# A change to a kernel

A Trainium2 kernel in Tile for eight cores. Each change is traced through the code before it is run; then its result is given, and at the end why.

## The inputs

From the reference program:

~~~python
kernel_name = 'mk_adj_resnorm_d4_adj_r2_09accc'
~~~

The reference program's inputs, by name, type and shape, before any split over the cores:

~~~text
x: bfloat16 [16, 512, 128]
adj: bfloat16 [512, 512]
L0_gnn_node_vec1: bfloat16 [512, 10]
L0_gnn_node_vec2: bfloat16 [10, 512]
L0_gnn_W: bfloat16 [896, 128]
L0_gnn_b: bfloat16 [128]
L1_gnn_W1: bfloat16 [256, 128]
L1_gnn_b1: bfloat16 [256]
L1_gnn_g1: bfloat16 [256]
L1_gnn_be1: bfloat16 [256]
L1_gnn_W2: bfloat16 [128, 256]
L1_gnn_b2: bfloat16 [128]
L1_gnn_g2: bfloat16 [128]
L1_gnn_be2: bfloat16 [128]
L2_gnn_Wg0: bfloat16 [128, 128]
L2_gnn_bg0: bfloat16 [128]
L2_gnn_Wg1: bfloat16 [128, 128]
L2_gnn_bg1: bfloat16 [128]
L2_gnn_Wih: bfloat16 [4, 512, 128]
L2_gnn_Whh: bfloat16 [4, 512, 128]
L2_gnn_bih: bfloat16 [4, 512]
L2_gnn_bhh: bfloat16 [4, 512]
L3_gnn_alpha_train: bfloat16 [512]
L3_gnn_w: bfloat16 [128, 128]
L3_gnn_d: bfloat16 [128]
L3_gnn_fc_in_w: bfloat16 [128, 128]
L3_gnn_fc_in_b: bfloat16 [128]
~~~

## The kernel

This version passes the check below.

~~~python
import math
from contextlib import ExitStack
from concourse import mybir
BF = mybir.dt.bfloat16
F32 = mybir.dt.float32
I32 = mybir.dt.int32
ALU = mybir.AluOpType
ACTF = mybir.ActivationFunctionType
AX = mybir.AxisListType
def input_shard_spec():
    return {"x": (("core_a", "core_b", "hbm"), None, None)}
def kernel(tc, ins, outs):
    nc = tc.nc
    out = outs[0]
    GROUPS = [list(range(8))]
    DT = 1.0 / 8.0
    EPS = 1e-5
    S128 = math.sqrt(128.0)
    V, A, P, TE = nc.vector, nc.scalar, nc.gpsimd, nc.tensor
    mm = nc.tensor.matmul
    GATE = [0, 1, 2, 3]
    with ExitStack() as es:
        sb = es.enter_context(tc.sbuf_pool(name="sb", bufs=1))
        wk = es.enter_context(tc.sbuf_pool(name="wk", bufs=2))
        pp = es.enter_context(tc.psum_pool(name="pp", bufs=1))
        es.enter_context(tc.manual_schedule())
        cnt = [0]
        def T(shape, dt, name):
            return sb.tile(shape, dt, name=name)
        def PS(bank, shape=(128, 512), dt=F32):
            cnt[0] += 1
            return pp.tile(list(shape), dt, name="ps%d" % cnt[0], offset=2048 * bank)
        A_sb = T([128, 4, 512], BF, "A_sb")
        xr = T([128, 2, 4, 128], BF, "xr")
        nv1 = T([128, 4, 10], BF, "nv1")
        nv2 = T([10, 512], BF, "nv2")
        W0 = T([128, 7, 128], BF, "W0")
        W1n = T([128, 2, 128], BF, "W1n")
        W2n = T([128, 256], BF, "W2n")
        Wg0 = T([128, 128], BF, "Wg0")
        Wg1 = T([128, 128], BF, "Wg1")
        Wihn = T([128, 4, 4, 128], BF, "Wihn")
        Whhn = T([128, 3, 4, 128], BF, "Whhn")
        w3 = T([128, 128], BF, "w3")
        fc = T([128, 128], BF, "fc")
        alp = T([128, 4], BF, "alp")
        b8 = T([128, 4, 128], BF, "b8")
        cols = T([128, 12], BF, "cols")
        adjv = ins["adj"].rearrange("(p t) m -> p t m", t=4)
        nc.sync.dma_start(out=nv1[:], in_=ins["L0_gnn_node_vec1"].rearrange("(p t) k -> p t k", t=4))
        nc.scalar.dma_start(out=nv2[:], in_=ins["L0_gnn_node_vec2"][:, :])
        nc.scalar.dma_start(out=alp[:], in_=ins["L3_gnn_alpha_train"].rearrange("(p t) -> p t", t=4))
        nc.sync.dma_start(out=A_sb[:, 0:2, :], in_=adjv[:, 0:2, :])
        nc.scalar.dma_start(out=A_sb[:, 2:4, :], in_=adjv[:, 2:4, :])
        nc.sync.dma_start(out=xr[:], in_=ins["x"].rearrange("b (p t) d -> p b t d", t=4))
        nc.scalar.dma_start(out=W0[:], in_=ins["L0_gnn_W"].rearrange("(k d) o -> d k o", d=128))
        A.preload_act_table_set("natural_log_exp_and_others")
        idn = T([128, 128], BF, "idn")
        ones = T([128, 128], BF, "ones")
        nones = T([128, 1], BF, "nones")
        E4 = T([128, 4, 512], BF, "E4")
        onesw = T([128, 512], BF, "onesw")
        V.memset(idn[:], 0.0)
        V.memset(onesw[:], 1.0)
        V.memset(ones[:], 1.0)
        V.memset(E4[:], 0.0)
        V.memset(nones[:], -1.0)
        V.memset(b8[:], 0.0)
        P.affine_select(out=idn[:], in_=idn[:], compare_op=ALU.not_equal, fill=1.0, base=0,
                        pattern=[[-1, 128]], channel_multiplier=1)
        Cm = T([128, 128], BF, "Cm")
        P.tensor_scalar(Cm[:], idn[:], -1.0 / 128.0, None, ALU.add)
        P.affine_select(out=E4[:], in_=E4[:], compare_op=ALU.not_equal, fill=1.0, base=0,
                        pattern=[[1, 4], [-1, 512]], channel_multiplier=4)
        def col(name, j, n=1):
            nc.sync.dma_start(out=cols[:, j:j + n], in_=ins[name][:].rearrange("(c p) -> p c", p=128))
        col("L0_gnn_b", 0)
        nc.sync.dma_start(out=W1n[:], in_=ins["L1_gnn_W1"].rearrange("(c p) d -> p c d", p=128))
        nc.sync.dma_start(out=W2n[:], in_=ins["L1_gnn_W2"][:, :])
        nc.sync.dma_start(out=w3[:], in_=ins["L3_gnn_w"][:, :])
        col("L3_gnn_d", 9)
        nc.sync.dma_start(out=fc[:], in_=ins["L3_gnn_fc_in_w"][:, :])
        col("L1_gnn_g1", 1, 2)
        col("L1_gnn_be1", 3, 2)
        nc.sync.dma_start(out=Wihn[:], in_=ins["L2_gnn_Wih"].rearrange("q (g m) h -> m q g h", g=4))
        col("L3_gnn_fc_in_b", 10)
        col("L1_gnn_g2", 5)
        col("L1_gnn_be2", 6)
        nc.sync.dma_start(out=Wg0[:], in_=ins["L2_gnn_Wg0"][:, :])
        nc.sync.dma_start(out=Wg1[:], in_=ins["L2_gnn_Wg1"][:, :])
        col("L2_gnn_bg0", 7)
        col("L2_gnn_bg1", 8)
        nc.sync.dma_start(out=b8[0:4], in_=ins["L2_gnn_bih"].rearrange("q (g m) -> g q m", g=4))
        nc.sync.dma_start(out=b8[4:8], in_=ins["L2_gnn_bhh"].rearrange("q (g m) -> g q m", g=4))
        nc.sync.dma_start(out=Whhn[:], in_=ins["L2_gnn_Whh"][1:4].rearrange("q (g m) h -> m q g h", g=4))
        b0c, g1c, be1c, g2c, be2c = cols[:, 0:1], cols[:, 1:3], cols[:, 3:5], cols[:, 5:6], cols[:, 6:7]
        bg0c, bg1c, d3c, fcbc = cols[:, 7:8], cols[:, 8:9], cols[:, 9:10], cols[:, 10:11]
        def bc(ap, n=128):
            return ap.to_broadcast([128, n])
        def rep4(ap, k=4):
            return ap.unsqueeze(1).to_broadcast([ap.shape[0], k, 128])
        def rb(ap):
            return ap.unsqueeze(2).to_broadcast([128, ap.shape[1], 128])
        WihT = T([128, 4, 4, 128], BF, "WihT")
        WhhT = T([128, 3, 4, 128], BF, "WhhT")
        idf = T([128, 128], F32, "idf")
        wTf = T([128, 2, 128], F32, "wTf")
        dcl = T([128, 1], F32, "dcl")
        idc = T([128, 128], F32, "idc")
        M1 = T([128, 128], F32, "M1")
        M2 = T([128, 128], F32, "M2")
        M4 = T([128, 128], F32, "M4")
        Q = T([128, 9, 128], F32, "Q")
        ImM = T([128, 128], F32, "ImM")
        S = T([128, 8, 128], F32, "S")
        Fb = T([128, 9, 128], F32, "Fb")
        G = T([128, 9, 128], BF, "G")
        bin9 = T([128, 9], F32, "bin9")
        Gp = T([128, 9, 128], BF, "Gp")
        Pn = T([128, 4, 512], BF, "Pn")
        P2T = T([128, 4, 512], BF, "P2T")
        P3T = T([128, 4, 512], BF, "P3T")
        alf = T([128, 4], F32, "alf")
        ind = T([128, 4, 256], BF, "ind")
        icol = T([128, 4], BF, "icol")
        Dg0 = T([128, 128], BF, "Dg0")
        ale = T([128, 4], F32, "ale")
        m1c = T([128, 4], F32, "m1c")
        alcb = T([128, 4], BF, "alcb")
        PT = T([128, 4, 512], BF, "PT")
        tmpP = T([128, 4, 512], BF, "tmpP")
        SH = 0.125
        CB = [float(math.comb(8, a)) for a in range(9)]
        def f_tr(W, D, q, bank, eng):
            p = PS(bank, (128, 4, 128), BF)
            for s in range(4):
                TE.transpose(p[:, s, :], W[:, q, GATE[s], :], idn[:])
            return lambda e=eng: e(out=D[:, q], in_=p[:])
        def f_c0():
            P.memset(m1c[:], -1.0)
            P.tensor_copy(out=idf[:], in_=idn[:])
            P.tensor_scalar(idc[:], idf[:], 1.0 - DT, None, ALU.mult)
            P.tensor_scalar(Q[:, 0, :], idf[:], -1.0 / 128.0, None, ALU.add)
            P.tensor_scalar(S[:, 7, :], Q[:, 0, :], DT, None, ALU.mult)
            for a in range(9):
                P.memset(bin9[:, a:a + 1], CB[a] / (128.0 * SH))
        def f_m2():
            p = PS(2, (128, 128))
            mm(p[:], lhsT=wTf[:, 1, :], rhs=wTf[:, 0, :], start=True, stop=True)
            V.scalar_tensor_tensor(out=M1[:], in0=p[:], scalar=DT, in1=idc[:], op0=ALU.mult, op1=ALU.add)
        def f_a():
            p = PS(3, (128, 2, 128))
            mm(p[:, 0, :], lhsT=M1[:], rhs=Q[:, 0, :], start=True, stop=True, skip_group_check=True)
            mm(p[:, 1, :], lhsT=M1[:], rhs=M1[:], start=True, stop=True, skip_group_check=True)
            A.copy(out=Q[:, 1, :], in_=p[:, 0, :])
            A.copy(out=M2[:], in_=p[:, 1, :])
        def f_b():
            p = PS(0, (128, 3, 128))
            mm(p[:, 0:2, :], lhsT=M2[:], rhs=Q[:, 0:2, :], start=True, stop=True, skip_group_check=True)
            mm(p[:, 2, :], lhsT=M2[:], rhs=M2[:], start=True, stop=True, skip_group_check=True)
            def ev():
                A.copy(out=Q[:, 2:4, :], in_=p[:, 0:2, :])
                A.copy(out=M4[:], in_=p[:, 2, :])
            return ev
        def f_c():
            p = PS(0, (128, 4, 128))
            mm(p[:], lhsT=M4[:], rhs=Q[:, 0:4, :], start=True, stop=True)
            return lambda: A.copy(out=Q[:, 4:8, :], in_=p[:])
        def f_d(bank):
            p = PS(bank, (128, 128))
            mm(p[:], lhsT=M4[:], rhs=Q[:, 4, :], start=True, stop=True)
            return lambda: V.tensor_copy(out=Q[:, 8, :], in_=p[:])
        def f_S(a, bank):
            p = PS(bank, (128, 128))
            mm(p[:], lhsT=ImM[:], rhs=S[:, a, :], start=True, stop=True)
            def ev():
                V.scalar_tensor_tensor(out=S[:, a - 1, :], in0=Q[:, 8 - a, :], scalar=DT * CB[a], in1=p[:],
                                       op0=ALU.mult, op1=ALU.add)
                if a == 1:
                    P.tensor_add(out=S[:, 0, :], in0=S[:, 0, :], in1=Q[:, 0, :])
            return ev
        def f_F(i, bank):
            p = PS(bank, (128, 3, 128))
            mm(p[:], lhsT=fc[:], rhs=Qb[:, 3 * i:3 * i + 3, :], start=True, stop=True)
            return lambda eng: eng(out=Fb[:, 3 * i:3 * i + 3, :], in_=p[:])
        def f_G(a):
            if a == 8:
                P.tensor_copy(out=G[:, 8, :], in_=Fb[:, 0, :])
            else:
                P.tensor_scalar(Fb[:, 8 - a, :], Fb[:, 8 - a, :], CB[a], None, ALU.mult)
                P.tensor_add(out=G[:, a, :], in0=Fb[:, 8 - a, :], in1=S[:, a, :])
        betc = T([128, 9], BF, "betc")
        Qb = T([128, 9, 128], BF, "Qb")
        def f_B0(bank):
            p = PS(bank, (128, 9))
            for k in range(9):
                mm(p[:, k:k + 1], lhsT=Qb[:, k, :], rhs=fcbc, start=True, stop=True, skip_group_check=True)
            return lambda: V.tensor_mul(out=betc[:], in0=p[:], in1=bin9[:])
        def f_Gp(i, bank):
            p = PS(bank, (128, 3, 128))
            mm(p[:], lhsT=Cm[:], rhs=G[:, 3 * i:3 * i + 3, :], start=True, stop=False, skip_group_check=True)
            for j in range(3):
                k = 8 - 3 * i - j
                mm(p[:, j, :], lhsT=bc(betc[:, k:k + 1]), rhs=idn[:], start=False, stop=(j == 2),
                   skip_group_check=True)
            return lambda eng: eng(out=Gp[:, 3 * i:3 * i + 3, :], in_=p[:])
        def f_P(dst, src, u, bank, ks=(0, 1, 2, 3), p=None):
            if p is None:
                p = PS(bank)
            for t in ks:
                mm(p[:], lhsT=Pn[:, t, u::4], rhs=src[:, t, :], start=(t == 0), stop=(t == 3))
            if ks[-1] < 3:
                return p
            return lambda eng: eng(out=dst[:, u, :], in_=p[:])
        def f_al():
            P.tensor_scalar(ale[:], ale[:], 1.0, None, ALU.add)
            P.tensor_tensor(out=alf[:], in0=ale[:], in1=m1c[:], op=ALU.pow)
            P.tensor_scalar(alf[:], alf[:], 0.5 * DT, None, ALU.mult)
            P.tensor_copy(out=alcb[:], in_=alf[:])
        def f_ind():
            P.tensor_add(out=icol[:], in0=idn[:, 0:4], in1=idn[:, 4:8])
            for s in range(4):
                P.tensor_copy(out=ind[:, s, :], in_=bc(icol[:, GATE[s]:GATE[s] + 1], 256))
            P.tensor_mul(out=Dg0[:], in0=idn[:], in1=bc(bg0c))
        def f_PT0(u):
            (P if u < 2 else V).tensor_sub(out=tmpP[:, u, :], in0=AT[:, u, :], in1=E4[:, u, :])
        def f_PT(u):
            P.tensor_mul(out=PT[:, u, :], in0=tmpP[:, u, :], in1=al_bc[:])
        def warm(bank, n, w=512):
            p = PS(bank)
            for _ in range(n):
                mm(p[:, 0:w], lhsT=onesw[:, 0:128], rhs=onesw[:, 0:w], start=True, stop=True)
        A.activation(ale[:], alp[:], ACTF.Exp, scale=-1.0)
        f_c0()
        warm(7, 5, 384)
        nv1T = T([10, 4, 128], BF, "nv1T")
        p = PS(0, (128, 4, 128), BF)
        for t in range(4):
            TE.transpose(p[0:10, t, :], nv1[:, t, :], idn[:])
        V.tensor_copy(out=nv1T[:], in_=p[0:10])
        warm(7, 3, 256)
        mx = T([128, 4], F32, "mx")
        nmx = T([128, 4], F32, "nmx")
        ssum = T([128, 4], F32, "ssum")
        zs = []
        for t in range(4):
            p = PS(1 + t)
            mm(p[:], lhsT=nv1T[:, t, :], rhs=nv2[:], start=True, stop=True)
            z = T([128, 512], F32, "z%d" % t)
            V.tensor_scalar(z[:], p[:], 0.0, 0.0, ALU.max, ALU.max, accum_out=mx[:, t:t + 1])
            V.tensor_scalar(nmx[:, t:t + 1], mx[:, t:t + 1], -1.0, None, ALU.mult)
            zs.append(z)
        def expo(t):
            e = wk.tile([128, 512], BF, name="e")
            A.activation(e[:], zs[t][:], ACTF.Exp, bias=nmx[:, t:t + 1], accum_out=ssum[:, t:t + 1])
        AT = T([128, 4, 512], BF, "AT")
        pA = [PS(b, (128, 4, 128), BF) for b in (5, 6, 7, 0)]
        for t in range(4):
            for u in range(4):
                TE.transpose(pA[u][:, t, :], A_sb[:, t, u::4], idn[:])
        def evA(eng, u):
            eng(out=AT[:, u, :].rearrange("q (p t) -> q t p", t=4), in_=pA[u][:])
        expo(0)
        expo(1)
        evA(A.copy, 0)
        expo(2)
        evA(A.copy, 1)
        expo(3)
        evA(V.tensor_copy, 2)
        evA(V.tensor_copy, 3)
        xT = T([128, 2, 512], BF, "xT")
        p = PS(1, (128, 2, 4, 128), BF)
        for b in range(2):
            for t in range(4):
                TE.transpose(p[:, b, t, :], xr[:, b, t, :], idn[:])
        A.copy(out=xT[:, 0, :].rearrange("q (p t) -> q t p", t=4), in_=p[:, 0])
        pxT = p
        def bcast(cl, name, bank, eng):
            p = PS(bank)
            for t in range(4):
                mm(p[:], lhsT=bc(cl[:, t:t + 1]), rhs=E4[:, t, :], start=(t == 0), stop=(t == 3))
            r = T([128, 512], BF, name)
            eng(out=r[:], in_=p[:])
            return r
        wt = T([128, 5, 128], F32, "wt")
        P.tensor_add(out=wt[:, 0, :], in0=W0[:, 0, :], in1=idn[:])
        P.tensor_add(out=wt[:, 1:3, :], in0=W0[:, 1:3, :], in1=W0[:, 3:5, :])
        P.tensor_copy(out=wt[:, 3:5, :], in_=W0[:, 5:7, :])
        dj = T([128, 4, 128], BF, "dj")
        for t in range(4):
            P.tensor_mul(out=dj[:, t, :], in0=A_sb[:, t, t::4], in1=idn[:])
        P.tensor_scalar(dcl[:], d3c, 0.0, 1.0, ALU.max, ALU.min)
        wm = T([128, 5], F32, "wm")
        V.tensor_reduce(out=wm[:], in_=wt[:], op=ALU.add, axis=AX.X)
        V.tensor_scalar(wm[:], wm[:], -1.0 / 128.0, None, ALU.mult)
        Wc = T([128, 5, 128], BF, "Wc")
        P.tensor_tensor(out=Wc[:], in0=wt[:], in1=rb(wm[:]), op=ALU.add)
        AE = T([128, 4, 512], BF, "AE")
        for u in range(3):
            P.tensor_add(out=AE[:, u, :], in0=AT[:, u, :], in1=E4[:, u, :])
        rs = T([128, 4], F32, "rs")
        V.reciprocal(rs[:], ssum[:])
        a4 = T([128, 4], BF, "a4")
        V.tensor_mul(out=a4[:], in0=ssum[:], in1=rs[:])
        V.tensor_copy(out=xT[:, 1, :].rearrange("q (p t) -> q t p", t=4), in_=pxT[:, 1])
        s_bc = T([128, 512], BF, "s_bc")
        p = PS(2)
        for u in range(4):
            mm(p[:], lhsT=ones[:], rhs=AT[:, u, :], start=(u == 0), stop=(u == 3))
        A.copy(out=s_bc[:], in_=p[:])
        pd = PS(4, (128, 4))
        for t in range(4):
            for u in range(4):
                mm(pd[:, t:t + 1], lhsT=AT[:, u, t::4], rhs=ones[:, 0:1], start=(u == 0), stop=False)
            for u in range(4):
                mm(pd[:, t:t + 1], lhsT=A_sb[:, u, t::4], rhs=ones[:, 0:1], start=False, stop=False)
            mm(pd[:, t:t + 1], lhsT=dj[:, t, :], rhs=nones[:], start=False, stop=True)
        a_bc = bcast(a4, "a_bc", 3, A.copy)
        p_m1 = PS(1, (128, 128), BF)
        TE.transpose(p_m1[:], w3[:], idn[:])
        lnd = T([128, 4], F32, "lnd")
        dinv = T([128, 4], F32, "dinv")
        dinvb = T([128, 4], BF, "dinvb")
        A.activation(lnd[:], pd[:], ACTF.Ln, bias=1.0)
        A.activation(dinvb[:], lnd[:], ACTF.Exp, scale=-0.5)
        A.activation(dinv[:], lnd[:], ACTF.Exp, scale=-0.5)
        A.copy(out=wTf[:, 0, :], in_=p_m1[:])
        A.mul(wTf[:, 1, :], p_m1[:], dcl[:, 0:1])
        scl = T([128, 4, 2, 512], BF, "scl")
        for b in range(2):
            V.tensor_mul(out=scl[:, 0, b], in0=xT[:, b], in1=s_bc[:])
            V.tensor_mul(out=scl[:, 1, b], in0=scl[:, 0, b], in1=s_bc[:])
        f_PT0(2)
        f_PT0(3)
        for b in range(2):
            V.tensor_mul(out=scl[:, 2, b], in0=xT[:, b], in1=a_bc[:])
            V.tensor_mul(out=scl[:, 3, b], in0=scl[:, 2, b], in1=a_bc[:])
            if b == 0:
                V.tensor_add(out=AE[:, 3, :], in0=AT[:, 3, :], in1=E4[:, 3, :])
        x1 = T([128, 2, 4, 128], BF, "x1")
        x1d = T([128, 2, 4, 128], BF, "x1d")
        pl0 = [PS(5, (128, 4, 128)), PS(6, (128, 4, 128))]
        for b in range(2):
            mm(pl0[b][:], lhsT=bc(b0c), rhs=rep4(Cm[:]), start=True, stop=False, skip_group_check=True)
        def l0mm(b, ks):
            for k in ks:
                for t in range(4):
                    src = xT[:, b, t::4] if k == 0 else scl[:, k - 1, b, t::4]
                    mm(pl0[b][:, t, :], lhsT=src, rhs=Wc[:, k, :], start=False, stop=(t == 3 and k == 4),
                       skip_group_check=True)
        l0mm(0, (0,))
        l0mm(1, (0,))
        di_bc = bcast(dinvb, "di_bc", 7, A.copy)
        l0mm(0, (1, 2, 3, 4))
        l0mm(1, (1, 2, 3, 4))
        AH = T([128, 4, 512], BF, "AH")
        for u in (2, 3):
            P.tensor_mul(out=AH[:, u, :], in0=AE[:, u, :], in1=di_bc[:])
        V.tensor_mul(out=AH[:, 0:2, :], in0=AE[:, 0:2, :], in1=di_bc[:].unsqueeze(1).to_broadcast([128, 2, 512]))
        f_m2()
        P.tensor_sub(out=ImM[:], in0=idf[:], in1=M1[:])
        f_ind()
        f_al()
        W12T = T([128, 4, 128], BF, "W12T")
        p = PS(0, (128, 4, 128), BF)
        for j, s in enumerate([W1n[:, 0, :], W1n[:, 1, :], W2n[:, 0:128], W2n[:, 128:256]]):
            TE.transpose(p[:, j, :], s, idn[:])
        pW12 = p
        def sumsq(p, n, eng, name):
            if eng is A:
                ss = T([128, n], F32, "ss" + name)
                for t in range(n):
                    j2 = wk.tile([128, 128], BF, name="j2a")
                    A.activation(j2[:], p[:, t, :], ACTF.Square, accum_out=ss[:, t:t + 1])
                return ss[:], 1.0 / 128.0
            st = T([128, n, 6], F32, "st" + name)
            mv = T([128, n, 2], F32, "mv" + name)
            for t in range(n):
                V.bn_stats(out=st[:, t, :], in_=p[:, t, :])
            for t in range(n):
                V.bn_aggr(out=mv[:, t, :], in_=st[:, t, :])
            return mv[:, :, 1], 1.0
        def rstd_act(r, ss, scale, n, name):
            l = wk.tile([128, n], F32, name="ln" + name)
            A.activation(l[:], ss, ACTF.Ln, scale=scale, bias=EPS)
            A.activation(r, l[:], ACTF.Exp, scale=-0.5)
        r0 = [T([128, 4], F32, "rl0_%d" % b) for b in range(2)]
        rd0 = [T([128, 4], F32, "rdl0_%d" % b) for b in range(2)]
        ss = [sumsq(pl0[0], 4, A, "l0"), sumsq(pl0[1], 4, V, "l0")]
        for b in range(2):
            rstd_act(r0[b][:], *ss[b], 4, "l0%d" % b)
            V.tensor_mul(out=rd0[b][:], in0=r0[b][:], in1=dinv[:])
            V.tensor_tensor(out=x1d[:, b], in0=pl0[b][:], in1=rb(rd0[b][:]), op=ALU.mult)
        A.copy(out=W12T[:], in_=pW12[:])
        f_a()
        warm(1, 4)
        snd1 = T([128, 2, 3], F32, "snd1")
        snd2 = T([128, 1, 3], F32, "snd2")
        P.memset(snd1[:], 1.0)
        P.memset(snd2[:], 1.0)
        for u in range(2):
            f_PT0(u)
        agT = T([128, 2, 512], BF, "agT")
        pag = [PS(7), PS(0)]
        h1p = {}
        st1 = T([128, 2, 2, 6], F32, "st1")
        def agg1(b, us):
            for u in us:
                mm(pag[b][:], lhsT=x1d[:, b, u, :], rhs=AH[:, u, :], start=(u == 0), stop=(u == 3))
        def w1mm(b):
            for c in range(2):
                p = PS(3 + 2 * b + c)
                mm(p[:], lhsT=W12T[:, c, :], rhs=agT[:, b, :], start=True, stop=True)
                V.bn_stats(out=st1[:, c, b, :], in_=p[:])
                h1p[b, c] = p
        for b in range(2):
            V.tensor_tensor(out=x1[:, b], in0=pl0[b][:], in1=rb(r0[b][:]), op=ALU.mult)
        agg1(0, range(4))
        A.copy(out=agT[:, 0, :], in_=pag[0][:])
        agg1(1, range(3))
        w1mm(0)
        agg1(1, (3,))
        A.copy(out=agT[:, 1, :], in_=pag[1][:])
        evS = f_S(7, 1)
        w1mm(1)
        for c in range(2):
            V.bn_aggr(out=snd1[:, c, 1:3], in_=st1[:, c, :, :])
        def send(snd, n, name):
            rcv = T([128, 8, n, 3], F32, name)
            with tc.collective(replica_groups=GROUPS, shared_outs=[rcv[:]], sems=1) as cc:
                inc = cc.remote_dma_broadcast_einops(rcv[:].rearrange("p r c k -> p r (c k)"),
                                                     snd[:].rearrange("p c k -> p (c k)"),
                                                     remote_sem=cc.sems[0], repeat="R p f -> S p R f")
                cc.wait_inc(cc.sems[0], inc, acquire=[rcv[:]])
            return rcv
        def bn_scale(rcv, n, gam, bet, name, mid):
            mv = T([128, n, 2], F32, name + "mv")
            for c in range(n):
                V.bn_aggr(out=mv[:, c, :], in_=rcv[:, :, c, :])
            mid()
            rstd = T([128, n], F32, name + "r")
            l = T([128, n], F32, name + "l")
            A.activation(l[:], mv[:, :, 1], ACTF.Ln, bias=EPS)
            A.activation(rstd[:], l[:], ACTF.Exp, scale=-0.5)
            sc = T([128, n], F32, name + "sc")
            nsc = T([128, n], F32, name + "nsc")
            sh = T([128, n], F32, name + "sh")
            V.scalar_tensor_tensor(out=nsc[:], in0=rstd[:], scalar=-1.0, in1=gam, op0=ALU.mult, op1=ALU.mult)
            V.tensor_mul(out=sc[:], in0=rstd[:], in1=gam)
            for c in range(n):
                V.scalar_tensor_tensor(out=sh[:, c:c + 1], in0=mv[:, c, 0:1], scalar=nsc[:, c:c + 1],
                                       in1=bet[:, c:c + 1], op0=ALU.mult, op1=ALU.add)
            return sc, sh
        for t in range(2):
            P.tensor_sub(out=A_sb[:, t, t::4], in0=A_sb[:, t, t::4], in1=idn[:])
        rcv1 = send(snd1, 2, "rcv1")
        for t in range(2, 4):
            P.tensor_sub(out=A_sb[:, t, t::4], in0=A_sb[:, t, t::4], in1=idn[:])
        def f_Pn(t, eng):
            if eng is A:
                A.mul(Pn[:, t, :], A_sb[:, t, :], alf[:, t:t + 1])
            else:
                V.tensor_scalar(Pn[:, t, :], A_sb[:, t, :], alf[:, t:t + 1], None, ALU.mult)
        evS()
        f_b()()
        al_bc = bcast(alcb, "al_bc", 2, A.copy)
        for u in range(4):
            f_PT(u)
        evS = f_S(6, 1)
        evt1 = f_tr(Wihn, WihT, 1, 7, A.copy)
        evt = f_tr(Wihn, WihT, 2, 2, A.copy)
        f_Pn(0, V)
        f_Pn(1, V)
        def mid1():
            evS()
        sc1, sh1 = bn_scale(rcv1, 2, g1c, be1c, "e1", mid1)
        evt1()
        P.tensor_copy(out=Qb[:, 0:4], in_=Q[:, 0:4])
        oT = T([128, 2, 512], BF, "oT")
        st2 = T([128, 2, 6], F32, "st2")
        hh = T([128, 2, 2, 512], BF, "hh")
        hl = T([128, 2, 512], BF, "hl")
        po = [PS(7), PS(1)]
        for b in range(2):
            A.activation(hh[:, b, 0, :], h1p[b, 0][:], ACTF.Relu, bias=sh1[:, 0:1], scale=sc1[:, 0:1])
            V.tensor_scalar(hl[:, b, :], h1p[b, 1][:], sc1[:, 1:2], sh1[:, 1:2], ALU.mult, ALU.add)
            V.tensor_scalar(hh[:, b, 1, :], hl[:, b, :], 0.0, None, ALU.max)
            for c in range(2):
                mm(po[b][:], lhsT=W12T[:, 2 + c, :], rhs=hh[:, b, c, :], start=(c == 0), stop=(c == 1))
            if b == 0:
                fc_ev = f_c()
                evt()
        fc_ev()
        f_Pn(2, A)
        f_Pn(3, A)
        evS = f_S(5, 0)
        for b in range(2):
            V.bn_stats(out=st2[:, b, :], in_=po[b][:])
            A.copy(out=oT[:, b, :], in_=po[b][:])
        V.bn_aggr(out=snd2[:, 0, 1:3], in_=st2[:])
        rcv2 = send(snd2, 1, "rcv2")
        evS()
        px2a = [PS(3, (128, 2, 128)), PS(7, (128, 2, 128))]
        px2b = PS(5, (128, 4, 128))
        for h in range(2):
            mm(px2a[h][:], lhsT=idn[:], rhs=x1[:, 0, 2 * h:2 * h + 2], start=True, stop=False, skip_group_check=True)
        mm(px2b[:], lhsT=idn[:], rhs=x1[:, 1], start=True, stop=False, skip_group_check=True)
        evS = f_S(4, 0)
        evt0 = f_tr(Wihn, WihT, 0, 1, A.copy)
        evP = [f_P(P2T, PT, 0, 4)]
        pP = f_P(P2T, PT, 1, 2, (0, 1))
        P.tensor_copy(out=Qb[:, 4:8], in_=Q[:, 4:8])
        def mid2():
            evS()
        sc2, sh2 = bn_scale(rcv2, 1, g2c, be2c, "e2", mid2)
        SC = T([128, 128], BF, "SC")
        DC = T([128, 128], BF, "DC")
        V.tensor_scalar(SC[:], Cm[:], sc2[:, 0:1], None, ALU.mult)
        V.tensor_scalar(DC[:], Cm[:], sh2[:, 0:1], None, ALU.mult)
        evt0()
        evP[0](A.copy)
        x2 = T([128, 2, 4, 128], BF, "x2")
        for t in range(4):
            mm(px2a[t // 2][:, t % 2, :], lhsT=oT[:, 0, t::4], rhs=SC[:], start=False, stop=False,
               skip_group_check=True)
        for h in range(2):
            mm(px2a[h][:], lhsT=ones[:], rhs=rep4(DC[:], 2), start=False, stop=True, skip_group_check=True)
        for t in range(4):
            mm(px2b[:, t, :], lhsT=oT[:, 1, t::4], rhs=SC[:], start=False, stop=False, skip_group_check=True)
        mm(px2b[:], lhsT=ones[:], rhs=rep4(DC[:]), start=False, stop=True, skip_group_check=True)
        evP.append(f_P(P2T, PT, 1, 2, (2, 3), pP))
        evS = f_S(3, 0)
        evd = f_d(1)
        pP = f_P(P2T, PT, 2, 6, (0, 1))
        st2x = T([128, 8, 6], F32, "st2x")
        mv2x = T([128, 8, 2], F32, "mv2x")
        r2x = T([128, 8], F32, "r2x")
        mh = T([128, 4], F32, "mh")
        P.memset(mh[:], -0.5)
        for t in range(2):
            j2 = wk.tile([128, 128], BF, name="j2a")
            A.activation(j2[:], px2a[0][:, t, :], ACTF.Square, scale=1.0 / S128, accum_out=mv2x[:, t, 1:2])
            V.bn_stats(out=st2x[:, 2 + t, :], in_=px2a[1][:, t, :])
        for t in (2, 3):
            V.bn_aggr(out=mv2x[:, t, :], in_=st2x[:, t, :])
        l2x = T([128, 4], F32, "l2x")
        A.activation(l2x[:], mv2x[:, 0:4, 1], ACTF.Ln, bias=EPS)
        A.activation(r2x[:, 0:4], l2x[:], ACTF.Exp, scale=-0.5)
        A.preload_act_table_set("sigmoid_and_others")
        for h in range(2):
            sl = slice(2 * h, 2 * h + 2)
            V.tensor_tensor(out=x2[:, 0, sl], in0=px2a[h][:], in1=rb(r2x[:, sl]), op=ALU.mult)
        for t in range(4):
            V.bn_stats(out=st2x[:, 4 + t, :], in_=px2b[:, t, :])
        for t in range(4):
            V.bn_aggr(out=mv2x[:, 4 + t, :], in_=st2x[:, 4 + t, :])
        evd()
        evS()
        P.tensor_scalar(l2x[:], mv2x[:, 4:8, 1], EPS, None, ALU.add)
        P.tensor_tensor(out=r2x[:, 4:8], in0=l2x[:], in1=mh[:], op=ALU.pow)
        VC = V.tensor_copy
        hT = T([128, 2, 512], BF, "hT")
        HB = T([128, 2, 512], BF, "HB")
        ag = T([128, 2, 512], BF, "ag")
        h1 = T([128, 2, 512], BF, "h1")
        gr = T([128, 2, 4, 128], BF, "gr")
        gp = {}
        def ev_v(dst, src, relu):
            V.tensor_scalar(dst, src, 0.0, None, ALU.max) if relu else VC(out=dst, in_=src)
        def ev_a(dst, src, relu):
            A.activation(dst, src, ACTF.Relu if relu else ACTF.Copy)
        HF = (slice(0, 256), slice(256, 512))
        def g1h(h, bank):
            p = PS(bank, (128, 256))
            for u in range(4):
                mm(p[:], lhsT=x2[:, 0, u, :], rhs=AT[:, u, HF[h]], start=(u == 0), stop=(u == 3))
            (ev_v if h else ev_a)(ag[:, 0, HF[h]], p[:], False)
        def g2p(h, bank):
            p = PS(bank, (128, 256))
            gp["g2", h] = p
            mm(p[:], lhsT=Dg0[:], rhs=s_bc[:, HF[h]], start=True, stop=False)
        def g2h(h):
            p = gp["g2", h]
            mm(p[:], lhsT=Wg0[:], rhs=ag[:, 0, HF[h]], start=False, stop=True)
            (ev_v if h else ev_a)(h1[:, 0, HF[h]], p[:], True)
        def g3p(h, bank):
            p = PS(bank, (128, 2, 128))
            gp["g3", h] = p
            mm(p[:], lhsT=bc(bg1c), rhs=rep4(idn[:], 2), start=True, stop=False, skip_group_check=True)
        def g3h(h):
            p = gp["g3", h]
            for t in range(2):
                mm(p[:, t, :], lhsT=h1[:, 0, 2 * h + t::4], rhs=Wg1[:], start=False, stop=(t == 1),
                   skip_group_check=True)
            (ev_v if h else ev_a)(gr[:, 0, 2 * h:2 * h + 2], p[:], False)
        def g4h(h, bank):
            p = PS(bank, (128, 256))
            for u in range(4):
                mm(p[:], lhsT=gr[:, 0, u, :], rhs=AT[:, u, HF[h]], start=(u == 0), stop=(u == 3))
            (ev_v if h else ev_a)(hT[:, 0, HF[h]], p[:], True)
        def g1(us, bank, ev=None):
            if us[0] == 0:
                gp[1] = PS(bank)
            for u in us:
                mm(gp[1][:], lhsT=x2[:, 1, u, :], rhs=AT[:, u, :], start=(u == 0), stop=(u == 3))
            if us[-1] == 3:
                ev(ag[:, 1, :], gp[1][:], False)
        def g2(bank, ev):
            p = PS(bank)
            mm(p[:], lhsT=Dg0[:], rhs=s_bc[:], start=True, stop=False)
            mm(p[:], lhsT=Wg0[:], rhs=ag[:, 1, :], start=False, stop=True)
            ev(h1[:, 1, :], p[:], True)
        def g3(bank, ev):
            p = PS(bank, (128, 4, 128))
            mm(p[:], lhsT=bc(bg1c), rhs=rep4(idn[:]), start=True, stop=False, skip_group_check=True)
            for t in range(4):
                mm(p[:, t, :], lhsT=h1[:, 1, t::4], rhs=Wg1[:], start=False, stop=(t == 3), skip_group_check=True)
            ev(gr[:, 1], p[:], False)
        def g4(bank, ev):
            p = PS(bank)
            for u in range(4):
                mm(p[:], lhsT=gr[:, 1, u, :], rhs=AT[:, u, :], start=(u == 0), stop=(u == 3))
            ev(hT[:, 1, :], p[:], True)
        units = []
        for b in range(2):
            us = []
            for half in range(2):
                sl = slice(256 * half, 256 * half + 256)
                us.append(dict(q=0, k=0, n=256, x=hT[:, b, sl], dst=HB[:, b, sl], last=True))
            for q, n, e in ((1, 256, 512), (2, 170, 510), (3, 128, 512)):
                for k in range(q + 1):
                    us.append(dict(q=q, k=k, n=n, x=HB[:, b, k:e:q + 1], dst=HB[:, b, q:e:q + 1], last=(k == q)))
            units.append(us)
        NU = len(units[0])
        def slots(k):
            return ((0, 0), (1, 1), (2, 2), (3, 3)) if k else ((0, 0), (1, 3), (2, 2))
        def pre(b, i):
            if i >= NU:
                return
            u = units[b][i]
            n, q, k = u["n"], u["q"], u["k"]
            if q < 3:
                g = PS(4 * b + 2 * (i % 2), (128, 4, 256))
            else:
                g = PS(4 * b + 2 + i % 2, (128, 4, 128))
            u["g"] = g
            if k:
                parts = ((slice(0, 4), slice(0, 4)),) if q == 3 else ((slice(0, 2), slice(0, 2)), (slice(2, 4), slice(2, 4)))
            elif q == 3:
                parts = ((slice(0, 2), slice(0, 4, 3)), (slice(2, 3), slice(2, 3)))
            else:
                parts = ((slice(0, 2), slice(0, 4, 3)), (slice(2, 3), slice(2, 3)))
            for m, (d, s) in enumerate(parts):
                mm(g[:, d, 0:n], lhsT=b8[:, q, :], rhs=ind[:, s, 0:n], start=(m == 0 or q < 3), stop=False,
                   skip_group_check=True)
            if k > 0:
                for j, w in slots(k):
                    mm(g[:, j, 0:n], lhsT=WihT[:, q, w, :], rhs=u["x"], start=False, stop=False, skip_group_check=True)
        def rec(b, i):
            u = units[b][i]
            g, n, q, k = u["g"], u["n"], u["q"], u["k"]
            for j, w in slots(k):
                if k:
                    mm(g[:, j, 0:n], lhsT=WhhT[:, q - 1, w, :], rhs=units[b][i - 1]["h"], start=False,
                       stop=True, skip_group_check=True)
                else:
                    mm(g[:, j, 0:n], lhsT=WihT[:, q, w, :], rhs=u["x"], start=False, stop=True, skip_group_check=True)
        def gates(b, i):
            u = units[b][i]
            g, n, k = u["g"], u["n"], u["k"]
            gt = wk.tile([128, 256], BF, name="gt%d" % b)
            sg = wk.tile([128, 3, 256], BF, name="sg%d" % b)
            u["o"] = sg[:, 2 if k else 1, 0:n]
            A.activation(sg[:, 0:2, 0:n], g[:, 0:2, 0:n], ACTF.Sigmoid)
            A.activation(gt[:, 0:n], g[:, 2, 0:n], ACTF.Tanh)
            c = wk.tile([128, 256], BF, name="c%d" % b)
            u["c"] = c
            if k:
                fcv = wk.tile([128, 256], BF, name="fc%d" % b)
                V.tensor_mul(out=fcv[:, 0:n], in0=sg[:, 1, 0:n], in1=units[b][i - 1]["c"][:, 0:n])
                V.tensor_mul(out=c[:, 0:n], in0=sg[:, 0, 0:n], in1=gt[:, 0:n])
                V.tensor_add(out=c[:, 0:n], in0=c[:, 0:n], in1=fcv[:, 0:n])
            else:
                V.tensor_mul(out=c[:, 0:n], in0=sg[:, 0, 0:n], in1=gt[:, 0:n])
        def osig(b, i):
            u = units[b][i]
            if u["k"] and "od" not in u:
                u["od"] = True
                A.activation(u["o"], u["g"][:, 3, 0:u["n"]], ACTF.Sigmoid)
        def outp(b, i):
            u = units[b][i]
            g, n = u["g"], u["n"]
            osig(b, i)
            tcn = wk.tile([128, 256], BF, name="tc%d" % b)
            A.activation(tcn[:, 0:n], u["c"][:, 0:n], ACTF.Tanh)
            if u["last"]:
                V.tensor_mul(out=u["dst"], in0=u["o"], in1=tcn[:, 0:n])
            else:
                h = wk.tile([128, 256], BF, name="h%d" % b)
                V.tensor_mul(out=h[:, 0:n], in0=u["o"], in1=tcn[:, 0:n])
                u["h"] = h[:, 0:n]
        x3 = T([128, 2, 4, 128], BF, "x3")
        x3T = T([128, 2, 4, 128], BF, "x3T")
        st3 = T([128, 2, 4, 6], F32, "st3")
        mv3 = T([128, 2, 4, 2], F32, "mv3")
        ve3 = T([128, 2, 4], F32, "ve3")
        r3 = T([128, 2, 4], F32, "r3")
        p3 = {}
        def l_mm(b, ts, bank):
            p = PS(bank, (128, len(ts), 128))
            for i, t in enumerate(ts):
                p3[b, t] = p[:, i, :]
                mm(p[:, i, :], lhsT=idn[:], rhs=x2[:, b, t, :], start=(i == 0), stop=False, skip_group_check=True)
                mm(p[:, i, :], lhsT=HB[:, b, t::4], rhs=Cm[:], start=False, stop=(i == len(ts) - 1),
                   skip_group_check=True)
        def l_st(b, ts):
            for t in ts:
                V.bn_stats(out=st3[:, b, t, :], in_=p3[b, t])
        def l_ag(b, ts):
            for t in ts:
                V.bn_aggr(out=mv3[:, b, t, :], in_=st3[:, b, t, :])
            sl = slice(ts[0], ts[-1] + 1)
            P.tensor_scalar(ve3[:, b, sl], mv3[:, b, sl, 1], EPS, None, ALU.add)
            P.tensor_tensor(out=r3[:, b, sl], in0=ve3[:, b, sl], in1=mh[:, 0:len(ts)], op=ALU.pow)
        def l_no(b, ts):
            for t in ts:
                V.tensor_scalar(x3[:, b, t, :], p3[b, t], r3[:, b, t:t + 1], SH, ALU.mult, ALU.add)
        def l_tr(b, ts, bank, eng):
            p = PS(bank, (128, len(ts), 128), BF)
            for i, t in enumerate(ts):
                TE.transpose(p[:, i, :], x3[:, b, t, :], idn[:])
            return lambda e=eng: e(out=x3T[:, b, ts[0]:ts[-1] + 1, :], in_=p[:])
        fin = T([128, 2, 4, 128], BF, "fin")
        every = T([128, 8, 2, 4, 128], BF, "every")
        outv = out.rearrange("(r b) (p t) d -> b p r t d", b=2, t=4)
        Zs = {}
        yT = T([128, 2, 2, 512], BF, "yT")
        yp = {}
        hp = {}
        def y_mm(b, us, banks, js=(0, 1)):
            for j in js:
                M = (PT, P2T)[j]
                if us[0] == 0:
                    yp[b, j] = PS(banks[j])
                for u in us:
                    mm(yp[b, j][:], lhsT=x3[:, b, u, :], rhs=M[:, u, :], start=(u == 0), stop=(u == 3))
        def y_ev(b, j, eng):
            eng(out=yT[:, b, j, :], in_=yp[b, j][:])
        def h_g(b, s, banks):
            ps = [PS(k, (128, 2, 128)) for k in banks]
            hp[b, s] = ps
            for j in range(3):
                for t in range(4):
                    lhsT = x3T[:, b, t, :] if j == 0 else yT[:, b, j - 1, t::4]
                    mm(ps[t // 2][:, t % 2, :], lhsT=lhsT, rhs=Gp[:, s + j, :], start=(j == 0 and t % 2 == 0),
                       stop=(s == 6 and j == 2 and t % 2 == 1), skip_group_check=True)
        def h_p(b, s):
            ps = hp[b, s]
            order = [(u, t) for u in (0, 1) for t in range(4)]
            order += [(u, t) for t in range(4) for u in (2, 3)]
            for u, t in order:
                mm(ps[t // 2][:, t % 2, :], lhsT=P3T[:, u, t::4], rhs=Zs[b][:, u, :], start=False,
                   stop=(u == 3 and t % 2 == 1), skip_group_check=True)
        def h_ev(b, s):
            Z = wk.tile([128, 4, 128], BF, name="Z%d" % b)
            A.copy(out=Z[:, 0:2, :], in_=hp[b, s][0][:])
            VC(out=Z[:, 2:4, :], in_=hp[b, s][1][:])
            Zs[b] = Z
        def final_st(b):
            ps = hp[b, 0]
            return [sumsq(ps[0], 2, A, "f0%d" % b), sumsq(ps[1], 2, V, "f1%d" % b)]
        def final(b, ss):
            ps = hp[b, 0]
            for h in range(2):
                rf = T([128, 2], F32, "rf%d%d" % (b, h))
                rstd_act(rf[:], *ss[h], 2, "f%d" % h)
                V.tensor_tensor(out=fin[:, b, 2 * h:2 * h + 2, :], in0=ps[h][:], in1=rb(rf[:]), op=ALU.mult)
            with tc.collective(replica_groups=GROUPS, shared_outs=[every[:, :, b]], sems=1) as cc:
                inc = cc.remote_dma_broadcast_einops(every[:, :, b].rearrange("p r t d -> p r (t d)"),
                                                     fin[:, b].rearrange("p t d -> p (t d)"),
                                                     remote_sem=cc.sems[0], repeat="R p f -> S p R f")
                cc.wait_inc(cc.sems[0], inc, acquire=[every[:, :, b]])
            for hf in range(2):
                rr = slice(4 * hf, 4 * hf + 4)
                (nc.sync if hf == 0 or b == 0 else nc.scalar).dma_start(out=outv[b][:, rr], in_=every[:, rr, b])
        T012, T3 = (0, 1, 2), (3,)
        R4 = (0, 1, 2, 3)
        P.tensor_copy(out=Qb[:, 8], in_=Q[:, 8])
        g1h(0, 3)
        g1h(1, 7)
        g2p(0, 4)
        g2p(1, 2)
        evP[1](A.copy)
        g2h(0)
        g2h(1)
        evP2 = f_P(P2T, PT, 2, 6, (2, 3), pP)
        pre(0, 0)
        V.tensor_tensor(out=x2[:, 1], in0=px2b[:], in1=rb(r2x[:, 4:8]), op=ALU.mult)
        evP2(A.copy)
        g3p(0, 3)
        g3p(1, 7)
        g3h(0)
        g3h(1)
        g1((0, 1), 6)
        pre(0, 1)
        g4h(0, 4)
        g4h(1, 5)
        rec(0, 0)
        g1((2, 3), 6, ev_v)
        rec(0, 1)
        gates(0, 0)
        gates(0, 1)
        ev0 = f_F(0, 7)
        ev1 = f_F(1, 4)
        evS = f_S(2, 5)
        outp(0, 0)
        outp(0, 1)
        g2(6, ev_a)
        evS()
        ev0(VC)
        ev1(VC)
        for a in range(8, 2, -1):
            if a != 3:
                f_G(a)
        evt0 = f_tr(Whhn, WhhT, 0, 5, VC)
        pre(0, 2)
        evt0()
        rec(0, 2)
        gates(0, 2)
        g3(6, ev_a)
        pre(0, 3)
        evS = f_S(1, 5)
        ev2 = f_F(2, 4)
        evP3 = f_P(P2T, PT, 3, 7)
        outp(0, 2)
        evS()
        ev2(VC)
        for a in range(3, -1, -1):
            f_G(a)
        rec(0, 3)
        evB0 = f_B0(5)
        gates(0, 3)
        osig(0, 3)
        evP3(A.copy)
        g4(6, ev_a)
        evt1 = f_tr(Whhn, WhhT, 1, 4, VC)
        outp(0, 3)
        evB0()
        evt1()
        evt3 = f_tr(Wihn, WihT, 3, 7, VC)
        evt3()
        pre(0, 4)
        pre(1, 0)
        rec(1, 0)
        gates(1, 0)
        rec(0, 4)
        gates(0, 4)
        pre(0, 5)
        outp(1, 0)
        outp(0, 4)
        evt2 = f_tr(Whhn, WhhT, 2, 7, VC)
        evt2()
        pre(1, 1)
        rec(1, 1)
        gates(1, 1)
        pP3 = {}
        for i in range(5, NU):
            j = i - 3
            rec(0, i)
            gates(0, i)
            if i == 5:
                outp(1, 1)
                pre(1, 2)
            rec(1, j)
            gates(1, j)
            pre(0, i + 1)
            pre(1, j + 1)
            evg = []
            if i == 7:
                evg.append(f_Gp(2, 1))
                pP3[0] = f_P(P3T, P2T, 0, 0, (0, 1))
            if i == 8:
                l_mm(0, T012, 1)
                evg.append(f_P(P3T, P2T, 0, 0, (2, 3), pP3[0]))
            if i == 9:
                pP3[1] = f_P(P3T, P2T, 1, 0, (0, 1))
            if i == 10:
                evg.append(f_P(P3T, P2T, 1, 0, (2, 3), pP3[1]))
                l_no(0, T012)
                ev = l_tr(0, T012, 1, A.copy)
                l_mm(1, T012, 5)
            outp(0, i)
            outp(1, j)
            if i == 8:
                l_st(0, T012)
            if i == 9:
                l_ag(0, T012)
            for e in evg:
                e(VC)
        ev()
        l_mm(0, T3, 2)
        l_st(0, T3)
        l_ag(0, T3)
        rec(1, 8)
        gates(1, 8)
        pre(1, 9)
        evg = f_Gp(1, 4)
        pP3[2] = f_P(P3T, P2T, 2, 0, (0, 1))
        y_mm(0, T012, (3, 1), (0,))
        l_st(1, T012)
        outp(1, 8)
        l_ag(1, T012)
        evg(A.copy)
        l_no(0, T3)
        rec(1, 9)
        gates(1, 9)
        pre(1, 10)
        evP = f_P(P3T, P2T, 2, 0, (2, 3), pP3[2])
        y_mm(0, T012, (3, 1), (1,))
        ev = l_tr(0, T3, 2, A.copy)
        outp(1, 9)
        ev()
        evP(VC)
        l_no(1, T012)
        y_mm(0, T3, (3, 1))
        rec(1, 10)
        gates(1, 10)
        y_ev(0, 0, A.copy)
        y_ev(0, 1, VC)
        evg = f_Gp(0, 4)
        evP = f_P(P3T, P2T, 3, 0)
        h_g(0, 6, (2, 7))
        outp(1, 10)
        A.preload_act_table_set("natural_log_exp_and_others")
        evP(VC)
        h_ev(0, 6)
        evg(A.copy)
        h_g(0, 3, (1, 3))
        l_mm(1, T3, 6)
        l_st(1, T3)
        l_ag(1, T3)
        ev = l_tr(1, T012, 5, A.copy)
        ev()
        h_p(0, 3)
        y_mm(1, T012, (0, 4))
        l_no(1, T3)
        h_ev(0, 3)
        y_mm(1, T3, (0, 4))
        ev = l_tr(1, T3, 5, A.copy)
        ev()
        y_ev(1, 0, A.copy)
        y_ev(1, 1, VC)
        h_g(0, 0, (2, 7))
        h_g(1, 6, (1, 3))
        h_p(0, 0)
        h_ev(1, 6)
        ss = final_st(0)
        h_g(1, 3, (5, 6))
        h_p(1, 3)
        final(0, ss)
        h_ev(1, 3)
        h_g(1, 0, (0, 4))
        h_p(1, 0)
        final(1, final_st(1))
~~~

## The check

Each version is built for the chip and then run in the instruction-level simulator with its race detector on. The run must end, and the outputs must be finite and agree with the reference within bounds. A version can fail by a data race, a semaphore race, a deadlock, NaN or inf, wrong values, a read of memory that it has not written, or a refusal by the build. The simulator fills memory that was never written with NaN and refuses most reads of bytes that still belong to an earlier tile. Tile gives a tile its slot at its first write; tiles of one tag take their slots in the order in which the code first writes them, while other ready work may be reordered; a deadlock over slots is found when the kernel is built.

## Change 1, to the kernel above

~~~diff
--- before.py
+++ after.py
@@ -469,6 +469,7 @@
         evS = f_S(6, 1)
         evt1 = f_tr(Wihn, WihT, 1, 7, A.copy)
         evt = f_tr(Wihn, WihT, 2, 2, A.copy)
+        warm(0, 4)
         f_Pn(0, V)
         f_Pn(1, V)
         def mid1():
@@ -487,9 +488,8 @@
             V.tensor_scalar(hh[:, b, 1, :], hl[:, b, :], 0.0, None, ALU.max)
             for c in range(2):
                 mm(po[b][:], lhsT=W12T[:, 2 + c, :], rhs=hh[:, b, c, :], start=(c == 0), stop=(c == 1))
-            if b == 0:
-                fc_ev = f_c()
-                evt()
+        fc_ev = f_c()
+        evt()
         fc_ev()
         f_Pn(2, A)
         f_Pn(3, A)
@@ -508,7 +508,6 @@
         evS = f_S(4, 0)
         evt0 = f_tr(Wihn, WihT, 0, 1, A.copy)
         evP = [f_P(P2T, PT, 0, 4)]
-        pP = f_P(P2T, PT, 1, 2, (0, 1))
         P.tensor_copy(out=Qb[:, 4:8], in_=Q[:, 4:8])
         def mid2():
             evS()
@@ -528,10 +527,9 @@
         for t in range(4):
             mm(px2b[:, t, :], lhsT=oT[:, 1, t::4], rhs=SC[:], start=False, stop=False, skip_group_check=True)
         mm(px2b[:], lhsT=ones[:], rhs=rep4(DC[:]), start=False, stop=True, skip_group_check=True)
-        evP.append(f_P(P2T, PT, 1, 2, (2, 3), pP))
+        evP.append(f_P(P2T, PT, 1, 2))
         evS = f_S(3, 0)
         evd = f_d(1)
-        pP = f_P(P2T, PT, 2, 6, (0, 1))
         st2x = T([128, 8, 6], F32, "st2x")
         mv2x = T([128, 8, 2], F32, "mv2x")
         r2x = T([128, 8], F32, "r2x")
@@ -554,8 +552,6 @@
             V.bn_stats(out=st2x[:, 4 + t, :], in_=px2b[:, t, :])
         for t in range(4):
             V.bn_aggr(out=mv2x[:, 4 + t, :], in_=st2x[:, 4 + t, :])
-        evd()
-        evS()
         P.tensor_scalar(l2x[:], mv2x[:, 4:8, 1], EPS, None, ALU.add)
         P.tensor_tensor(out=r2x[:, 4:8], in0=l2x[:], in1=mh[:], op=ALU.pow)
         VC = V.tensor_copy
@@ -785,97 +781,102 @@
                 (nc.sync if hf == 0 or b == 0 else nc.scalar).dma_start(out=outv[b][:, rr], in_=every[:, rr, b])
         T012, T3 = (0, 1, 2), (3,)
         R4 = (0, 1, 2, 3)
-        P.tensor_copy(out=Qb[:, 8], in_=Q[:, 8])
         g1h(0, 3)
         g1h(1, 7)
         g2p(0, 4)
+        evP[1](A.copy)
         g2p(1, 2)
-        evP[1](A.copy)
         g2h(0)
         g2h(1)
-        evP2 = f_P(P2T, PT, 2, 6, (2, 3), pP)
-        pre(0, 0)
-        V.tensor_tensor(out=x2[:, 1], in0=px2b[:], in1=rb(r2x[:, 4:8]), op=ALU.mult)
-        evP2(A.copy)
+        evd()
+        evS()
+        P.tensor_copy(out=Qb[:, 8], in_=Q[:, 8])
         g3p(0, 3)
         g3p(1, 7)
+        V.tensor_tensor(out=x2[:, 1], in0=px2b[:], in1=rb(r2x[:, 4:8]), op=ALU.mult)
+        pre(0, 0)
         g3h(0)
         g3h(1)
         g1((0, 1), 6)
-        pre(0, 1)
         g4h(0, 4)
         g4h(1, 5)
+        pre(0, 1)
         rec(0, 0)
         g1((2, 3), 6, ev_v)
         rec(0, 1)
         gates(0, 0)
         gates(0, 1)
-        ev0 = f_F(0, 7)
-        ev1 = f_F(1, 4)
-        evS = f_S(2, 5)
+        pP = f_P(P2T, PT, 2, 7, (0, 1))
         outp(0, 0)
         outp(0, 1)
         g2(6, ev_a)
-        evS()
+        evP2 = f_P(P2T, PT, 2, 7, (2, 3), pP)
+        ev0 = f_F(0, 4)
+        ev1 = f_F(1, 5)
+        evP2(A.copy)
         ev0(VC)
         ev1(VC)
         for a in range(8, 2, -1):
-            if a != 3:
-                f_G(a)
-        evt0 = f_tr(Whhn, WhhT, 0, 5, VC)
+            f_G(a)
         pre(0, 2)
-        evt0()
         rec(0, 2)
         gates(0, 2)
+        evt0 = f_tr(Whhn, WhhT, 0, 4, VC)
+        evS = f_S(2, 5)
+        evt0()
+        evS()
         g3(6, ev_a)
         pre(0, 3)
-        evS = f_S(1, 5)
-        ev2 = f_F(2, 4)
-        evP3 = f_P(P2T, PT, 3, 7)
         outp(0, 2)
-        evS()
-        ev2(VC)
-        for a in range(3, -1, -1):
-            f_G(a)
         rec(0, 3)
-        evB0 = f_B0(5)
         gates(0, 3)
         osig(0, 3)
-        evP3(A.copy)
         g4(6, ev_a)
-        evt1 = f_tr(Whhn, WhhT, 1, 4, VC)
+        evB0 = f_B0(5)
+        ev2 = f_F(2, 4)
+        evB0()
+        evt1 = f_tr(Whhn, WhhT, 1, 7, VC)
+        evP3 = f_P(P2T, PT, 3, 6, (0, 1))
         outp(0, 3)
-        evB0()
+        ev2(A.copy)
         evt1()
-        evt3 = f_tr(Wihn, WihT, 3, 7, VC)
-        evt3()
+        f_G(2)
+        f_G(1)
         pre(0, 4)
+        rec(0, 4)
+        gates(0, 4)
+        evP3 = f_P(P2T, PT, 3, 6, (2, 3), evP3)
         pre(1, 0)
         rec(1, 0)
         gates(1, 0)
-        rec(0, 4)
-        gates(0, 4)
         pre(0, 5)
+        outp(0, 4)
+        evP3(A.copy)
         outp(1, 0)
-        outp(0, 4)
-        evt2 = f_tr(Whhn, WhhT, 2, 7, VC)
-        evt2()
+        rec(0, 5)
         pre(1, 1)
         rec(1, 1)
+        gates(0, 5)
         gates(1, 1)
+        outp(0, 5)
         pP3 = {}
         for i in range(5, NU):
             j = i - 3
-            rec(0, i)
-            gates(0, i)
             if i == 5:
                 outp(1, 1)
                 pre(1, 2)
+                pre(0, 6)
+            else:
+                rec(0, i)
+                gates(0, i)
+                pre(0, i + 1)
             rec(1, j)
             gates(1, j)
-            pre(0, i + 1)
             pre(1, j + 1)
             evg = []
+            if i == 5:
+                evt3 = f_tr(Wihn, WihT, 3, 2, VC)
+                evt3()
             if i == 7:
                 evg.append(f_Gp(2, 1))
                 pP3[0] = f_P(P3T, P2T, 0, 0, (0, 1))
@@ -889,8 +890,15 @@
                 l_no(0, T012)
                 ev = l_tr(0, T012, 1, A.copy)
                 l_mm(1, T012, 5)
-            outp(0, i)
+            if i > 5:
+                outp(0, i)
             outp(1, j)
+            if i == 6:
+                evS = f_S(1, 2)
+                evt2 = f_tr(Whhn, WhhT, 2, 0, VC)
+                evS()
+                f_G(0)
+                evt2()
             if i == 8:
                 l_st(0, T012)
             if i == 9:
~~~

### Trace

1. The diff, in order.
 - `warm(0, 4)` is added: four matmuls into PSUM bank 0.
 - `f_c()`/`evt()` move from inside the `po` loop to after it (banks 0 and 2).
 - `f_P(P2T, PT, 1, 2)` becomes one piece. The bank 6 piece for u=2 goes away there.
 - `evd()`, `evS()` and the `Qb[:, 8]` copy move after `g2h` (banks 1 and 0).
 - `evP[1]` moves before `g2p(1, 2)`, and `x2[:, 1]` moves after `g3p`.
 - P2T u=2 goes to bank 7, `f_F` 0/1/2 to banks 4/5/4, `f_tr` of Whhn 0/1/2 to banks 4/7/0, and Wihn 3 to bank 2. `f_S(2)` stays on bank 5, `f_S(1)` goes to bank 2, and P2T u=3 goes to bank 6 in halves.
 - Units (0,4), (0,5) and (1,0) are reordered, and trip i=5 of the loop no longer does `rec/gates/outp(0,5)`.

2. `warm(0, 4)`. Who owns bank 0? The last owner is `f_b()()`, whose two `A.copy` reads precede it in the code. The reads use `onesw`, memset at the top, with legal shapes. Next on bank 0 is `f_c`, also TensorE. Nothing reads the warm tile, so nothing depends on its values.

3. `evt` now holds bank 2 through both trips of the `po` loop. That loop uses banks 7 and 1 for `po` and reads `h1p` in banks 3 to 6, so bank 2 is untouched. `po` on 7 follows `evt1()`; `po` on 1 follows `evS()` inside `mid1`. `fc_ev()` writes `Q[:, 4:8]` before `f_S(5, 0)` takes bank 0, and before `f_S(4)`, whose evacuation reads `Q[:, 4]`. The `Qb[:, 4:8]` copy is later still.

4. Is bank 2 free for the whole `f_P(P2T, PT, 1, 2)`? `evt()` drained it after the loop. It accumulates t=0..3 with start at 0 and stop at 3, and returns a lambda, so `evP[1](A.copy)` is callable. That copy now stands before `g2p(1, 2)` claims bank 2. In either arrangement the tile is read before its bank passes on.

5. Do the delayed `evd`/`evS` meet a new owner of banks 1 and 0? `f_S(3, 0)` and `f_d(1)` fill them. Until the evacuation the only banks the code newly takes are 3, 7, 4 and 2. `pre(0, 0)` takes 4 x 256 x 4 = 4096 bytes per partition, banks 0 and 1, and comes after both evacuations. `Qb[:, 8]` is copied after `evd()` writes `Q[:, 8]`. Its first readers, `f_B0` and `f_F(2)`, come much later.

6. `px2b` stays in bank 5 until `V.tensor_tensor(out=x2[:, 1]...`. The first new owner is `g4h(1, 5)`, after it, and `g1((0, 1), 6)`, the first reader of `x2[:, 1]`, is also after it. Could a cycle arise through `r2x`? Its `pow` on GpSimd precedes the `Qb[:, 8]` copy there, and that copy waits only on VectorE's earlier `evd`. All waits point backward in the code.

7. Bank 6 for `g1` last held `h1p[1, 1]`, long read. `pre(0, 1)` takes banks 2 and 3: `g2p(1)` was drained by `g2h(1)` and `g3p(0)` by `g3h(0)`. Bank 7 for `pP` follows `g3h(1)`. Between the halves of u=2 only `g2(6)` runs on TensorE, so no start flag clears the bits of bank 7. `evP2(A.copy)` drains it.

8. `f_F(0, 4)` and `f_F(1, 5)` follow the `g4h` evacuations and read `Qb[0:6]`. `f_G` for a=8..3 needs `Fb[0..5]` and S[7..3]. Has S[3] been written, now that a=3 is no longer skipped? `f_S(4, 0)` writes S[a-1]=S[3], evacuated in `mid2`. `f_S(2, 5)` reads S[2], written by the moved `evS()`, and yields S[1]; `f_G(2)` and `f_G(1)` follow it and `ev2`, which writes `Fb[6:9]`.

9. First units. `pre(0, 2)` on banks 0/1 follows `gates(0, 0)`. `evt0()` writes WhhT[0] from bank 4 before `rec(0, 3)`, its first use. `pre(0, 3)` on 2/3 follows `gates(0, 1)`. `f_B0(5)` follows the S[1] evacuation and `f_F(2, 4)` follows `evt0()`. WhhT[1] comes from bank 7, free after `evP2`, and `evt1()` precedes `rec(0, 5)`.

10. P2T u=3 in bank 6: `g4` evacuates first. The name `evP3` holds a PSUM tile after the first call; is it called as a function in that state? No: it is passed as `p=`, and the second call's return, a lambda, is what `evP3(A.copy)` calls. In between, `pre/rec(0, 4)` use banks 0/1. `pre(1, 0)` on 4/5 follows `ev2` and `evB0`. `pre(0, 5)` on 2/3 follows `osig(0, 3)` and `outp(0, 3)`. `pre(1, 1)` on 6/7 follows `evP3(A.copy)` and `evt1()`.

11. Loop by hand.
 - i=5, j=2: `rec/gates/outp(0, 5)` have been done once above, and the branch skips them. `outp(1, 1)`, `pre(1, 2)` (banks 4/5, unit (1,0) read), `pre(0, 6)` (banks 0/1, unit (0,4) read), `rec/gates(1, 2)`, `pre(1, 3)` on 6/7. `evt3` on bank 2 follows `outp(0, 5)`, the last read of unit 5's banks 2/3.
 - i=6: `rec(0, 6)` uses unit 5's `h`; `pre(0, 7)` is q=3 on bank 3. After `outp(0, 6)`, `f_S(1, 2)` takes bank 2 (drained by `evt3()`) and `evt2` takes bank 0, whose unit 6 is fully read. Then S[0], `f_G(0)` and WhhT[2] are written.
 - i=7: `rec(0, 7)` needs WihT[3], present. `pre(0, 8)` takes bank 2 after `evS()`. `f_Gp(2, 1)` takes bank 1 and P3T takes bank 0 after `evt2()`; all four P2T slices are written.
 - i=8 first uses WhhT[2], present. i=10, the last, makes `pre(0, 11)` return at once, as `i >= NU`.
 
12. Rotating tags with two slots: `gates(0, 4)`, `outp(0, 4)`, `gates(0, 5)`, `outp(0, 5)` keep at most two live `c0`, `sg0` and `h0`. Unit 4's `c` is read in `gates(0, 5)`, before unit 6's takes its slot. Batch 1 alternates gates and outp. No slot is requested before its old readers stand in the code.

13. Other dependencies: `f_Gp(1)` and `f_Gp(0)` need G[0..5] and betc; `f_G(0)` at i=6 and `evB0()` precede them. The arithmetic is unchanged except for which engine drains `ev2`, and ScalarE can read PSUM and write SBUF. Collectives and their semaphores are untouched.

14. Weighing: every moved read still precedes its bank's next owner, and each weight slice is written before use. The riskiest new access is `f_S(1, 2)`/`evt2` on banks 2 and 0 between recurrent units; `evt3()`, `outp(0, 6)` and the later `pre(0, 8)` close it. The forecast is a pass.

Verdict before the run: it passes the check (chance of passing: 92 in 100).

### Result

The version passed the check.

## Why change 1 passed

A near version read memory that it had not written, or went out of bounds:

~~~text
concourse.bass_interp.WorkerFailure: Worker process crashed during simulation: 1 (exit code 1), 2 (exit code 1), 3 (exit code 1), 5 (exit code 1), 6 (exit code 1), 7 (exit code 1), 8 (exit code 1)
Worker 1 raised RuntimeError: Attempt to read data for sbuf tensor Q_176 (id: 37) accessed memory that's uninitialized
(The other workers' errors are in this exception's `raised`, and on stderr.)
~~~

From that version to this one:

~~~diff
--- before.py
+++ after.py
@@ -782,5 +782,4 @@
         T012, T3 = (0, 1, 2), (3,)
         R4 = (0, 1, 2, 3)
-        P.tensor_copy(out=Qb[:, 8], in_=Q[:, 8])
         g1h(0, 3)
         g1h(1, 7)
~~~

The rule comes from the code: the copy into `Qb[:, 8]` must stand after the write of `Q[:, 8]`. The only writer printed for that slice is the lambda of `f_d`, `V.tensor_copy(out=Q[:, 8, :], in_=p[:])`, run by `evd()`; `f_a`, `f_b` and `f_c` write `Q[:, 1]` to `Q[:, 7]`, and `f_c0` writes `Q[:, 0, :]`.

The change delays `evd()` from before `P.tensor_scalar(l2x[:], ...)` to after `g2h(1)`. In the starting kernel the copy ahead of `g1h(0, 3)` was safe because `evd()` came earlier still. Now that old place precedes the writer. The changed kernel removes the line there and places the copy after `evd()` and `evS()`, so the read sees written bytes and waits for the evacuation.

The near version differs by one line, `P.tensor_copy(out=Qb[:, 8], in_=Q[:, 8])` ahead of `g1h(0, 3)`. Its message names a read of `Q_176` as uninitialized, and not the line; but this copy is the only line that differs, and the slice it reads, `Q[:, 8]`, is the one slice of Q not yet written there.

The delayed evacuations also keep banks 0 and 1 until `pre(0, 0)`, which comes after both; banks 3, 7, 4 and 2 are the ones taken meanwhile.

On a chip. No chip run of this version is shown, and a pass in the simulator leaves that open.

The trace in hindsight. The forecast was right. Step 5 decided it: it notes that "`Qb[:, 8]` is copied after `evd()` writes `Q[:, 8]`", which is the place where the near version failed. The pass, of the build and of the simulator with the race detector on, settles as far as the check goes the bank handovers of steps 5 to 7 and 9 to 11 and the two-slot tags of step 12. Step 14 called `f_S(1, 2)`/`evt2` the riskiest new access; the near version shows the delayed `evd()` and its reader to be a closer hazard, one the trace had closed. No step rested on left-out lines.

To carry over. When the evacuation that writes a slice of an SBUF tile is delayed, find every copy of that slice and check that it stands after the new place, and that no copy remains at the old one.
